# A change to a kernel

A Trainium2 kernel in raw Bass. Each change is traced through the code before it is run; then its result is given, and at the end why.

## The inputs

From the reference program:

~~~python
kernel_name = 'mk_cond_resid_d1_seqx_r2_6301cc'
_drawn_inputs = setup_inputs
def setup_inputs(seed: int=0):
    np.random.seed(seed)
    _w = jnp.asarray
    def _rec_inputs():
        import jax
        import jax.numpy as jnp
        _rk = jax.random.key(seed)
        x = -0.0002928 + 1 * jax.random.normal(jax.random.fold_in(_rk, 1), (8, 512, 512), jnp.float32)
        _lenS = 512 - jax.random.randint(jax.random.fold_in(_rk, 7), (8,), 0, max(1, 512 // 4) + 1, jnp.int32)
        _lenS2 = 512 - jax.random.randint(jax.random.fold_in(_rk, 8), (8,), 0, max(1, 512 // 4) + 1, jnp.int32)
        cond_1024 = 0.0061147 + 1.02565 * jax.random.normal(jax.random.fold_in(_rk, 11), (8, 512), jnp.float32)
        return (x, cond_1024)
    x, cond_1024 = _rec_inputs()
    def _L0_cond_setup():
        import jax, jax.numpy as jnp
        import numpy as np
        D_MODEL = 512
        NUM_HEADS = 16
        HEAD_DIM = D_MODEL // NUM_HEADS
        def _split_heads(t):
            B, S, _ = t.shape
            return t.reshape(B, S, NUM_HEADS, HEAD_DIM).transpose(0, 2, 1, 3)
        key = jax.random.key(seed)
        ks = jax.random.split(key, 8)
        B, S = (4, 512)
        scale = 1.0 / np.sqrt(D_MODEL)
        return {'x': jax.random.normal(ks[0], (B, S, D_MODEL), jnp.float32), 'tokens': jax.random.normal(ks[1], (B, 1, D_MODEL), jnp.float32), 'Wq': jax.random.normal(ks[2], (D_MODEL, D_MODEL), jnp.float32) * scale, 'bq': jnp.zeros((D_MODEL,), jnp.float32), 'Wk': jax.random.normal(ks[3], (D_MODEL, D_MODEL), jnp.float32) * scale, 'bk': jnp.zeros((D_MODEL,), jnp.float32), 'Wv': jax.random.normal(ks[4], (D_MODEL, D_MODEL), jnp.float32) * scale, 'bv': jnp.zeros((D_MODEL,), jnp.float32)}
    _L0_cond_all = _L0_cond_setup()
    _L0_cond_in = {k: v for k, v in _L0_cond_all.items() if k in ('Wq', 'bq', 'Wk', 'bk', 'Wv', 'bv')}
    del _L0_cond_all
    return {'x': x, 'cond_1024': cond_1024, 'L0_cond_Wq': _L0_cond_in['Wq'], 'L0_cond_bq': _L0_cond_in['bq'], 'L0_cond_Wk': _L0_cond_in['Wk'], 'L0_cond_bk': _L0_cond_in['bk'], 'L0_cond_Wv': _L0_cond_in['Wv'], 'L0_cond_bv': _L0_cond_in['bv']}
def setup_inputs(seed=0):
    import zlib
    import numpy as np
    out = dict(_drawn_inputs(seed))
    spreads = {'L0_cond_bq': (0.0, 0.38), 'L0_cond_bk': (0.0, 0.8), 'L0_cond_bv': (0.0, 0.1)}
    factors = {}
    for name, (base, spread) in spreads.items():
        noise = np.random.default_rng([zlib.crc32(name.encode()), seed]).standard_normal(out[name].shape)
        drawn = base * np.exp(spread * noise) if base else spread * noise
        out[name] = jnp.asarray(drawn.astype(out[name].dtype))
    for name, factor in factors.items():
        out[name] = (out[name] * factor).astype(out[name].dtype)
    return out
~~~

## The kernel

This version passes the check below. Parts that the changes do not touch are left out, as marked.

~~~python
from contextlib import ExitStack
import concourse.bass as bass
from concourse import mybir
F32 = mybir.dt.float32
F32R = mybir.dt.float32r
ALU = mybir.AluOpType
ACT = mybir.ActivationFunctionType
AXX = mybir.AxisListType.X
P = 128
B, S, D = 8, 512, 512
H, HD = 16, 32
KC = D // P
G = B * KC
NSLOT = 3
NB = 2
SLOTS = 16
SCALE = float(HD) ** -0.5
FIN = 4
WARM = 3
MAX_LEAD = 9
PROJ = (0, 1, 3, 3, 3, 3, 3, 3, 3, 3, 3, 3, 2, 1, 1, 1)
VALUES_AT = 1
TURN_AT = 9
V_AT, X_AT, Q_HI_AT, K_HI_AT = 4, 5, 10, 16
Q_LO_AT, K_LO_AT = 11, 17
FINISH_AT = (1, 1, 1, 1)
SUMS_AT = (4, 6)
END_Q_HI_AT, END_Q_LO_AT, END_K_HI_AT, END_K_LO_AT, END_V_AT = 4, 5, 10, 11, 16
END_MAXIMA = ((1, 1, 1, 1, 1, 1, 1, 1, 1, 1, 1, 1, 1, 1, 1, 1), (1, 1, 1, 1, 1, 1, 1, 0, 0, 0, 0, 0, 0, 0, 0, 0))
END_VALUES_AT = ((5, 11), (4, 10), (3, 9))
END_TOTALS_AT = ((2, 15), (3, 3), (3, 12))
END_SUMS_AT = 13
LAST_EARLY_AT = 12
END_KEY_SUMS_AT = 504
def cond_attention(nc, xT, condT, wqT, wkT, wvT, biasT, outT):
    with ExitStack() as ctx:
        def sb(name, shape, dt=F32):
            return ctx.enter_context(nc.sbuf_tensor(name, shape, dt))
        def sem(name):
            return ctx.enter_context(nc.semaphore(name))
        Qs = sb("Qs", [P, NSLOT, 4, S], F32R)
        Ks = sb("Ks", [P, NSLOT, 4, S], F32R)
        Pt = sb("Pt", [P, KC, 4, S])
        A = sb("A", [P, 4, S])
        room = nc.sbuf_base
        sb("weights", [P, 6, KC, D])
        Wh = nc.alloc_sbuf_tensor_at("Wh", [P, 3, KC, D], F32R, offset=room)
        Wl = nc.alloc_sbuf_tensor_at("Wl", [P, 3, KC, D], F32R, offset=room + 4 * 3 * KC * D)
        Pt2 = nc.alloc_sbuf_tensor_at("Pt2", [P, KC, 4, S], F32, offset=room)
        A2 = nc.alloc_sbuf_tensor_at("A2", [P, 4, S], F32, offset=room + 4 * KC * 4 * S)
        ends = nc.alloc_sbuf_tensor_at("ends", [P, 4, S], F32, offset=room + 4 * (KC + 1) * 4 * S)
        Xh = sb("Xh", [P, 2, KC, S], F32R)
        Xl = sb("Xl", [P, 2, KC, S], F32R)
        V = sb("V", [P, 2, KC, D])
        xr = sb("xr", [P, 2, S])
        hi = sb("hi", [P, 2, S], F32R)
        lo = sb("lo", [P, 2, S], F32R)
# ... lines 58 to 60 left out
        rc = sb("rc", [P, 16])
        mf = sb("mf", [P, 2, 16])
        mx = sb("mx", [P, 2, 32], F32R)
        mt = sb("mt", [P, 2, 32])
        ones = sb("ones", [P, HD])
# ... lines 66 to 71 left out
        bank = [ctx.enter_context(nc.psum_tensor(f"bank{i}", [P, 512], F32)) for i in range(8)]
        MXB = bank[0:2]
        STB = bank[2:4]
        OB = bank[4:6]
        RB = bank[6:8]
# ... lines 77 to 96 left out
        a_wv = sem("a_wv")
# ... lines 98 to 106 left out
        v_lo = sem("v_lo")
        v_mx = sem("v_mx")
        v_mt = sem("v_mt")
        v_s = sem("v_s")
        v_f = sem("v_f")
        v_mh = sem("v_mh")
        v_ml = sem("v_ml")
        t_tc = sem("t_tc")
        t_tb = sem("t_tb")
        t_pj = sem("t_pj")
        t_vj = sem("t_vj")
        t_mx = sem("t_mx")
        t_st = sem("t_st")
        t_pv = sem("t_pv")
        t_l = sem("t_l")
        wdram = [wqT, wkT, wvT]
        wraw = [Pt[:, i, :, :] for i in range(3)]
        xraw = Pt[:, 3, :, :]
        part = [rr, ot]
        RANGES = ((0, 1), (1, 2), (2, 4))
        turns = {}
        def ring_bank(use):
            return RB[turns[use] % NB]
        def freed(use):
            kind, g = use
            return {"q": (v_lo, 2 * g + 1), "k": (v_lo, 2 * g + 2), "v": (a_v, g + 1)}[kind]
        def v_bank():
            return ring_bank(("v", G - 1))
        def k_bank():
            return ring_bank(("k", G - 1))
        THREE = SLOTS * (G - 3) + 4
        def st_bank(u):
            return (STB + [v_bank()])[(u - THREE) % 3] if u >= THREE else STB[u % 2]
        def o_bank(g):
            return {G - 3: k_bank(), G - 2: OB[1], G - 1: OB[0]}[g] if g >= G - 3 else OB[g % 2]
        def stacked(qk, g):
            return (Xh, Xl)[qk][:, 0, :, :] if g == G - 1 else (Qs, Ks)[qk][:, g % NSLOT, :, :]
        def exponentials(g):
            return Pt2 if g in (G - 3, G - 1) else Pt
        def added_up(g):
            return {G - 3: A2[:, :, :], G - 2: V[:, 0, :, :]}[g] if g >= G - 3 else A[:, :, :]
        def res_rows(g):
            i = g - (G - 4)
            return (hi, lo)[i // 2][:, i % 2, :].bitcast(F32) if i >= 0 else res[:, :]
        def out_rows(g):
            return ends[:, g - (G - 4), :] if g >= G - 4 else ot[:, :]
        def st_unit(g, kc, j):
            return SLOTS * g + 4 * kc + j + 1
        def finished(g, i):
            return FIN * g + i
        def due(t, n, at, ahead, first=0):
            g = t - at // SLOTS + ahead
            return g if n == at % SLOTS and first <= g < G else None
        def tensor_program(e):
            order = []
            def take(use):
                turns[use] = len(order)
                order.append(use)
                if len(order) > NB:
                    e.wait_ge(*freed(order[-1 - NB]))
                return ring_bank(use)
            def x_wait(b, kc):
                if b == 0:
                    e.wait_ge(v_x, kc + 1)
                else:
                    e.wait_ge(p_x, KC * (b - 1) + kc + 1)
            def project_qk(qk, g, n):
# ... lines 174 to 187 left out
                if n == 11:
                    m.then_inc(t_pj, 1)
            def weights_wait(qk, c, i):
                if i == 0:
                    e.wait_ge(a_w, 2 * c + qk + 1)
                elif i == 2 and c < 2:
                    e.wait_ge(v_w, 2 * c + qk + 1)
                elif i == 2:
                    e.wait_ge(p_w, KC + 2 * (c - 2) + qk + 1)
            def warm_up():
                e.wait_ge(v_c, 2)
                for i in range(WARM):
                    e.matmul(MXB[0][:, 0:256], res[:, 0:P], res[:, 0:256], start=True, stop=True)
            def condition(qk, i):
                c0, c1 = RANGES[i]
                if qk == 0 and i == 0:
                    e.wait_ge(d_c, 16)
                if i >= 1:
                    e.wait_ge(a_tc, 2 * (i - 1) + qk + 1)
                for c in range(c0, c1):
                    e.wait_ge(d_w[qk][c], 16)
                for kc in range(KC):
                    m = e.matmul(STB[qk][32 * kc:32 * kc + 32, c0 * P:c1 * P], cT[:, kc, :],
                                 wraw[qk][:, c0:c1, kc * P:(kc + 1) * P], start=True, stop=True)
                m.then_inc(t_tc, 1)
            def condition_sum(qk, i):
                c0, c1 = RANGES[i]
                if qk == 0 and i == 0:
                    e.wait_ge(p_sel, 5)
                else:
                    e.wait_ge(v_tb, 2 * i + qk)
                e.wait_ge(a_tc, 2 * i + qk + 1)
                for c in range(c0, c1):
                    m = e.matmul(OB[0][:, (qk * KC + c) * B:(qk * KC + c + 1) * B], part[qk][:, c * P:(c + 1) * P],
                                 sel[:, 0:B], start=True, stop=True)
                m.then_inc(t_tb, 1)
            def project_v(g, n):
                b, c = divmod(g, KC)
                kc, i = divmod(n, 3)
                use = ("v", g)
                if n == 0:
                    take(use)
                if i == 0 and g == 0:
                    e.wait_ge(p_w, kc + 1)
                if i == 0 and c == 0:
                    x_wait(b, kc)
                x, w = ((Xh, Wh), (Xl, Wh), (Xh, Wl))[i]
                m = e.matmul(ring_bank(use)[:, :], x[:, b % 2, kc, c * P:(c + 1) * P], w[:, 2, kc, :],
                             start=(n == 0), stop=(n == 11))
                if n == 11:
                    m.then_inc(t_vj, 1)
            def project(kind, g, n):
                if kind == "v":
                    project_v(g, n)
                else:
                    project_qk("qk".index(kind), g, n)
            def maxima(u, total=None):
                g, m = divmod(u, SLOTS)
                qc, j = divmod(m, 4)
                sl = g % NSLOT
                q, k = stacked(0, g), stacked(1, g)
                if u >= 2:
                    e.wait_ge(v_mx, u - 1)
                if total is not None:
                    e.wait_ge(v_f, finished(total, 1))
                if m == 0:
                    e.wait_ge(d_st[sl][0], 16 * 3 * (g // NSLOT + 1))
                    e.wait_ge(d_st[sl][1], 16 * 3 * (g // NSLOT + 1))
                e.matmul(MXB[u % 2][:, :], q[0:96, j, qc * P:(qc + 1) * P], k[0:96, j, :],
                         start=True, stop=True).then_inc(t_mx, 1)
            def scores(g, n):
                kc, j = divmod(n, 4)
                q, k = stacked(0, g), stacked(1, g)
                if n == 0:
                    e.wait_ge(d_mr[g % 2], 64 * (g // 2 + 1))
                    if g < NSLOT:
                        e.wait_ge(p_ks, g + 1)
                    if g == G - 1:
                        e.wait_ge(d_ks, 16)
                u = SLOTS * g + n
                if u < 2:
                    e.wait_ge(a_tc, 5 + u)
                elif u < THREE:
                    e.wait_ge(a_e, u - 1)
                elif u < THREE + 2:
                    e.wait_ge(a_e, THREE)
                elif u == THREE + 2:
                    e.wait_ge(a_v, G)
                else:
                    e.wait_ge(a_e, u - 2)
                e.matmul(st_bank(u)[:, :], k[0:98, j, kc * P:(kc + 1) * P], q[0:98, j, :],
                         start=True, stop=True).then_inc(t_st, 1)
            def values(g, chunks):
                b, c = divmod(g, KC)
                if chunks[0] == 0:
                    if g == G - 3:
                        e.wait_ge(v_lo, 2 * G)
                    elif g >= G - 2:
                        e.wait_ge(v_f, finished(g - 3, FIN))
                    elif g >= 2:
                        e.wait_ge(v_f, finished(g - 2, FIN))
                if g == 0:
                    e.wait_ge(v_tb, 6)
                for kc in chunks:
                    if c == 0:
                        e.wait_ge(a_v, KC * b + kc + 1)
                    e.wait_ge(a_e, st_unit(g, kc, 3))
                    for j in range(4):
                        h = 4 * c + j
                        m = e.matmul(o_bank(g)[32 * j:32 * j + 32, :], V[:, b % 2, kc, h * HD:(h + 1) * HD],
                                     exponentials(g)[:, kc, j, :], start=(kc == 0), stop=(kc == KC - 1))
                    m.then_inc(t_pv, 1)
            def totals(g, bk):
                e.wait_ge(v_s, 2 * (g + 1))
                for j in range(4):
                    m = e.matmul(bk[32 * j:32 * j + 32, 0:16], sel[:, :], part_sums[:, g % 2, j, :],
                                 start=True, stop=True)
                m.then_inc(t_l, 1)
            def end_totals(g):
                if g == G - 5:
                    e.wait_ge(v_mx, SLOTS * G - 1)
                else:
                    e.wait_ge(v_f, finished(g - 1, 1))
                totals(g, MXB[0])
            def last_sums(g, bk, parts):
                for kc in parts:
                    if kc < 0:
                        e.wait_ge(p_a, 3 * g + 1)
                    else:
                        e.wait_ge(a_e, st_unit(g, kc, 3))
                    for j in range(4):
                        m = e.matmul(bk[32 * j:32 * j + 32, :], ones[:, :],
                                     added_up(g)[:, j, :] if kc < 0 else exponentials(g)[:, kc, j, :],
                                     start=(kc <= 0), stop=(kc == KC - 1))
                if parts[-1] == KC - 1:
                    m.then_inc(t_l, 1)
            warm_up()
# ... lines 325 to 344 left out
            first = [(k, g, n) for k, g in (("v", 0), ("v", 1), ("v", 2), ("q", 2), ("k", 2)) for n in range(12)]
            done = 0
            for u in range(SLOTS + MAX_LEAD):
                maxima(u)
                if u in (3, 4):
                    condition(u - 3, 2)
                if u in (7, 8):
                    condition_sum(u - 7, 2)
                more = 2 if u < SLOTS else 3
                for k, g, n in first[done:done + more]:
                    project(k, g, n)
                done += more
            for k, g, n in first[done:]:
                project(k, g, n)
            for t in range(G - 3):
                work = [(k, t + 3, n) for k in ("vqk" if t < G - 4 else "qkv") for n in range(12)]
                done = 0
                for n in range(SLOTS):
                    scores(t, n)
                    u = SLOTS * (t + 1) + n + MAX_LEAD
                    maxima(u, t - 2 if n == VALUES_AT + 1 and t >= 2 else None)
                    for k, g, i in work[done:done + PROJ[n]]:
                        project(k, g, i)
                    done += PROJ[n]
                    if n == VALUES_AT and t >= 1:
                        if t >= 2:
                            e.wait_ge(v_mx, u)
                            totals(t - 2, MXB[(u + 1) % 2])
                        values(t - 1, range(KC))
            u = SLOTS * (G - 2) + MAX_LEAD
            for i in range(3):
                t = G - 3 + i
                for n in range(SLOTS):
                    scores(t, n)
                    if i < 2:
                        for _ in range(END_MAXIMA[i][n]):
                            maxima(u)
                            u += 1
                    if n == END_VALUES_AT[i][0]:
                        values(t - 1, (0, 1))
                    if n == END_VALUES_AT[i][1]:
                        values(t - 1, (2, 3))
                    for g in range(3):
                        if (i + 1, n) == END_TOTALS_AT[g]:
                            end_totals(G - 5 + g)
                    if i == 2 and n == END_SUMS_AT:
                        e.wait_ge(v_mx, SLOTS * G)
                        last_sums(G - 2, MXB[1], (-1, 2, 3))
                    if i == 2 and n == LAST_EARLY_AT:
                        values(G - 1, (0, 1))
            e.wait_ge(v_f, finished(G - 3, 1))
            last_sums(G - 1, MXB[0], (0, 1, 2))
            values(G - 1, (2,))
            last_sums(G - 1, MXB[0], (3,))
            values(G - 1, (3,))
        def scalar_program(e):
            def w_hi(qk, c):
                e.wait_ge(d_w[qk][c], 16)
                e.activation(Wh[:, qk, c, :], wraw[qk][:, c, :], ACT.Copy).then_inc(a_w, 1)
            def wv_hi(kc):
                e.wait_ge(d_w[2][kc], 16)
                e.activation(Wh[:, 2, kc, :], wraw[2][:, kc, :], ACT.Copy).then_inc(a_wv, 1)
            def x0_hi(kc):
                e.wait_ge(d_x0[kc], 16)
                e.activation(Xh[:, 0, kc, :], xraw[:, kc, :], ACT.Copy).then_inc(a_x, 1)
            def x_hi(b, kc):
                n = KC * (b - 1) + kc
                e.wait_ge(d_x[n % 2], 16 * (n // 2 + 1))
                if b >= 2 and kc == 0:
                    e.wait_ge(t_pj, 2 * KC * (b - 1))
                    e.wait_ge(t_vj, KC * (b - 1))
                e.activation(Xh[:, b % 2, kc, :], xr[:, n % 2, :], ACT.Copy).then_inc(a_x, 1)
            def copy_part(qk, i):
                c0, c1 = RANGES[i]
                e.wait_ge(t_tc, 2 * i + qk + 1)
                e.activation(part[qk][:, c0 * P:c1 * P], STB[qk][:, c0 * P:c1 * P], ACT.Copy).then_inc(a_tc, 1)
            def qk_hi(qk, g):
                b, c = divmod(g, KC)
                e.wait_ge(t_pj, 2 * g + qk + 1)
                if b == 0:
                    e.wait_ge(v_tb, 2 * min(c, 2) + qk + 1)
                if g >= 1:
                    e.wait_ge(d_st[(g - 1) % NSLOT][qk], 16 * 3 * ((g - 1) // NSLOT + 1))
                e.activation(hi[:, qk, :], ring_bank(("qk"[qk], g))[:, :], ACT.Identity,
                             bias=tb[:, qk, c, b:b + 1]).then_inc(a_hi, 1)
            def v_copy(g):
                b, c = divmod(g, KC)
                e.wait_ge(t_vj, g + 1)
                if b >= 2 and c == 0:
                    e.wait_ge(t_pv, KC * KC * (b - 1))
                e.activation(V[:, b % 2, c, :], ring_bank(("v", g))[:, :], ACT.Copy).then_inc(a_v, 1)
            def exps(g, n):
                kc, j = divmod(n, 4)
                u = SLOTS * g + n
                if n == 0 and g == G - 3:
                    e.wait_ge(t_pj, 2 * G)
                    e.wait_ge(t_vj, G)
                elif j == 0 and g >= 1 and g != G - 3:
                    before = g - 1 if g < G - 3 else g - 2
                    e.wait_ge(t_pv, KC * before + kc + 1)
                    e.wait_ge(p_a, 3 * before + max(kc, 1))
                e.wait_ge(t_st, u + 1)
                e.activation(exponentials(g)[:, kc, j, :], st_bank(u)[:, :], ACT.Exp, scale=SCALE).then_inc(a_e, 1)
# ... lines 448 to 476 left out
            for g in range(3):
                v_copy(g)
            x_hi(1, 2)
            qk_hi(0, 2)
            qk_hi(1, 2)
            for t in range(G):
                for n in range(SLOTS):
                    exps(t, n)
                    if (g := due(t, n, V_AT if t < G - 4 else END_V_AT, 3, 3)) is not None and (t < G - 4 or g == G - 1):
                        v_copy(g)
                    if (g := due(t, n, X_AT, 3, 3)) is not None and g + KC < G:
                        x_hi(g // KC + 1, g % KC)
                    if (g := due(t, n, Q_HI_AT if t < G - 4 else END_Q_HI_AT, 3, 3)) is not None:
                        qk_hi(0, g)
                    if (g := due(t, n, K_HI_AT, 3, 3)) is not None and g < G - 1:
                        qk_hi(1, g)
                    if t == G - 4 and n == END_K_HI_AT:
                        qk_hi(1, G - 1)
        def vector_program(e):
            def w_lo(qk, c):
                e.wait_ge(a_w, 2 * c + qk + 1)
                e.tensor_tensor(Wl[:, qk, c, :], wraw[qk][:, c, :], Wh[:, qk, c, :].bitcast(F32),
                                ALU.subtract).then_inc(v_w, 1)
            def x0_lo(kc):
                e.wait_ge(a_x, kc + 1)
                e.tensor_tensor(Xl[:, 0, kc, :], xraw[:, kc, :], Xh[:, 0, kc, :].bitcast(F32),
                                ALU.subtract).then_inc(v_x, 1)
            def bias(qk, i):
                c0, c1 = RANGES[i]
                e.wait_ge(t_tb, 2 * i + qk + 1)
                if i == 0 and qk == 0:
                    e.wait_ge(v_b2, 1)
                e.tensor_tensor(tb[:, qk, c0:c1, :],
                                OB[0][:, (qk * KC + c0) * B:(qk * KC + c1) * B].rearrange("p (c b) -> p c b", b=B),
                                b2[:, qk, c0:c1].unsqueeze(2).to_broadcast([P, c1 - c0, B]), ALU.add).then_inc(v_tb, 1)
            def qk_lo(qk, g):
                b, c = divmod(g, KC)
                e.wait_ge(a_hi, 2 * g + qk + 1)
                if g >= 1:
                    e.wait_ge(d_st[(g - 1) % NSLOT][qk], 16 * 3 * ((g - 1) // NSLOT + 1))
                e.scalar_tensor_tensor(lo[:, qk, :], ring_bank(("qk"[qk], g))[:, :], tb[:, qk, c, b:b + 1],
                                       hi[:, qk, :].bitcast(F32), ALU.add, ALU.subtract).then_inc(v_lo, 1)
            def row_maxima(u):
                g, m = divmod(u, SLOTS)
                qc, j = divmod(m, 4)
                if m == 0 and g >= 2:
                    e.wait_ge(p_ml, g - 1)
                e.wait_ge(t_mx, u + 1)
                e.reduce_max(mf[:, g % 2, 4 * j + qc:4 * j + qc + 1], MXB[u % 2][:, :], AXX).then_inc(v_mx, 1)
            def last_parts(g):
                e.wait_ge(v_mx, SLOTS * (g + 1))
                e.wait_ge(v_mt, g - 1)
                e.tensor_copy(mx[:, g % 2, 0:16], mf[:, g % 2, :]).then_inc(v_mh, 1)
                e.wait_ge(v_mh, g - (G - 2) + 1)
                e.tensor_tensor(mx[:, g % 2, 16:32], mf[:, g % 2, :], mx[:, g % 2, 0:16].bitcast(F32),
                                ALU.subtract).then_inc(v_ml, 1)
            def maxima_turned(g):
                if g < G - 2:
                    e.wait_ge(p_ml, g + 1)
                else:
                    e.wait_ge(v_ml, g - (G - 2) + 1)
                if g >= 2:
                    e.wait_ge(d_mr[g % 2], 64 * (g // 2))
                e.transpose(mt[:, g % 2, :], mx[:, g % 2, :].bitcast(F32)).then_inc(v_mt, 1)
            def key_sums(g, i):
                if i == 0:
                    e.wait_ge(p_a, 3 * (g + 1))
                    if g >= 2:
                        e.wait_ge(t_l, g - 1)
                e.tensor_reduce(part_sums[:, g % 2, 2 * i:2 * i + 2, :].rearrange("p j n -> p (j n)"),
                                added_up(g)[:, 2 * i:2 * i + 2, :].rearrange("p j (n i) -> p (j n) i", i=32), AXX, ALU.add,
                                apply_transpose=True).then_inc(v_s, 1)
            def sums_inverted(g, bk):
                e.wait_ge(t_l, g + 1)
                if g >= 1:
                    e.wait_ge(v_f, finished(g - 1, FIN))
                e.reciprocal(rc[:, :], bk[:, 0:16]).then_inc(v_f, 1)
            def last_sums_inverted(g, bk):
                e.wait_ge(t_l, g + 1)
                e.wait_ge(v_f, finished(g - 1, FIN))
                e.transpose(rr[:, :], bk[:, :]).then_inc(v_s, 1)
                e.wait_ge(v_s, g + G - 1)
                e.reciprocal(rc[:, :], rr[:, :].rearrange("p (n i) -> p n i", i=32)[:, :, 0]).then_inc(v_f, 1)
            def inverse_turned(g):
                e.wait_ge(v_f, finished(g, 1))
                e.transpose(rr[:, :].rearrange("p (n i) -> p n i", i=32),
                            rc[:, :].unsqueeze(2).to_broadcast([P, 16, 32])).then_inc(v_f, 1)
            def normalised(g):
                O = o_bank(g)
                e.wait_ge(v_f, finished(g, 2))
                e.wait_ge(t_pv, KC * (g + 1))
                e.tensor_tensor(O[:, :], O[:, :], rr[:, :], ALU.mult).then_inc(v_f, 1)
            def added(g):
                O = o_bank(g)
                c = g % KC
                e.wait_ge(v_f, finished(g, 3))
                if g < G - 4:
                    e.wait_ge(d_res, 16 * (g + 1))
                else:
                    e.wait_ge(d_res_last, 64)
                if 1 <= g < G - 4:
                    e.wait_ge(d_out, 16 * g)
                e.scalar_tensor_tensor(out_rows(g), O[:, :], bqk[:, 2, c:c + 1], res_rows(g),
                                       ALU.add, ALU.add).then_inc(v_f, 1)
            e.memset(cT[:, :, :], 0.0).then_inc(v_c, 1)
            e.memset(res[:, 0:256], 0.0).then_inc(v_c, 1)
# ... lines 583 to 592 left out
            for g in (0, 1):
                for qk in (0, 1):
                    bias(qk, g)
                    qk_lo(qk, g)
            for u in range(SLOTS + MAX_LEAD):
                row_maxima(u)
                if u in (7, 8):
                    bias(u - 7, 2)
                if u == SLOTS + 3:
                    maxima_turned(0)
            for qk in (0, 1):
                qk_lo(qk, 2)
            for t in range(G - 3):
                for n in range(SLOTS):
                    row_maxima(SLOTS * (t + 1) + n + MAX_LEAD)
                    if (g := due(t, n, TURN_AT, 1, 1)) is not None:
                        maxima_turned(g)
                    if (g := due(t, n, Q_LO_AT if t < G - 4 else END_Q_LO_AT, 3, 3)) is not None:
                        qk_lo(0, g)
                    if t == G - 4 and n == END_K_LO_AT:
                        qk_lo(1, G - 1)
                    if (g := due(t, n, FINISH_AT[0], -2)) is not None:
                        sums_inverted(g, MXB[(SLOTS + VALUES_AT + 1 + MAX_LEAD) % 2])
                    if (g := due(t, n, FINISH_AT[1], -2)) is not None:
                        inverse_turned(g)
                    if (g := due(t, n, FINISH_AT[2], -2)) is not None:
                        normalised(g)
                    if (g := due(t, n, FINISH_AT[3], -2)) is not None:
                        added(g)
                    if (g := due(t, n, K_LO_AT, 3, 3)) is not None:
                        qk_lo(1, g)
                    if (g := due(t, n, SUMS_AT[0], -1)) is not None:
                        key_sums(g, 0)
                    if (g := due(t, n, SUMS_AT[1], -1)) is not None:
                        key_sums(g, 1)
            def finish(g):
                sums_inverted(g, MXB[0])
                inverse_turned(g)
                normalised(g)
                added(g)
            for u in range(SLOTS * (G - 2) + MAX_LEAD, SLOTS * G):
                row_maxima(u)
                if u == END_KEY_SUMS_AT:
                    key_sums(G - 4, 0)
                    key_sums(G - 4, 1)
                if u % SLOTS == SLOTS - 1:
                    last_parts(u // SLOTS)
                    maxima_turned(u // SLOTS)
            finish(G - 5)
            finish(G - 4)
            key_sums(G - 3, 0)
            key_sums(G - 3, 1)
            finish(G - 3)
            last_sums_inverted(G - 2, MXB[1])
            inverse_turned(G - 2)
            normalised(G - 2)
            added(G - 2)
            last_sums_inverted(G - 1, MXB[0])
            inverse_turned(G - 1)
            normalised(G - 1)
            added(G - 1)
        def pool_program(e):
            def x_lo(b, kc):
                n = KC * (b - 1) + kc
                e.wait_ge(a_x, KC + n + 1)
                e.tensor_tensor(Xl[:, b % 2, kc, :], xr[:, n % 2, :], Xh[:, b % 2, kc, :].bitcast(F32),
                                ALU.subtract).then_inc(p_x, 1)
            def parts(g):
                e.wait_ge(v_mx, SLOTS * (g + 1))
                if g >= 2:
                    e.wait_ge(v_mt, g - 1)
                e.tensor_copy(mx[:, g % 2, 0:16], mf[:, g % 2, :]).then_inc(p_mh, 1)
                e.wait_ge(p_mh, g + 1)
                e.tensor_tensor(mx[:, g % 2, 16:32], mf[:, g % 2, :], mx[:, g % 2, 0:16].bitcast(F32),
                                ALU.subtract).then_inc(p_ml, 1)
            def add(g, kc):
                if kc == 1 and g == G - 3:
                    e.wait_ge(t_pj, 2 * G)
                    e.wait_ge(t_vj, G)
                elif kc == 1 and g == G - 2:
                    e.wait_ge(t_pv, KC * (G - KC))
                elif kc == 1 and g >= 1:
                    e.wait_ge(v_s, 2 * g)
                if kc > 1:
                    e.wait_ge(p_a, 3 * g + kc - 1)
                e.wait_ge(a_e, st_unit(g, kc, 3))
                sums, ex = added_up(g), exponentials(g)
                e.tensor_tensor(sums, ex[:, 0, :, :] if kc == 1 else sums, ex[:, kc, :, :], ALU.add).then_inc(p_a, 1)
            e.memset(sel[:, :], 0.0).then_inc(p_sel, 1)
            for j in range(4):
# ... lines 683 to 685 left out
            e.wait_ge(p_sel, 5)
            for sl in range(NSLOT):
                e.memset(Ks[96:98, sl, :, :].bitcast(F32), -1.0).then_inc(p_ks, 1)
            e.wait_ge(p_ks, NSLOT)
            for kc in range(KC):
                e.wait_ge(a_wv, kc + 1)
                e.tensor_tensor(Wl[:, 2, kc, :], wraw[2][:, kc, :], Wh[:, 2, kc, :].bitcast(F32),
                                ALU.subtract).then_inc(p_w, 1)
            for c in (2, 3):
                for qk in (0, 1):
                    e.wait_ge(a_w, 2 * c + qk + 1)
                    e.tensor_tensor(Wl[:, qk, c, :], wraw[qk][:, c, :], Wh[:, qk, c, :].bitcast(F32),
                                    ALU.subtract).then_inc(p_w, 1)
            x_lo(1, 0)
            x_lo(1, 1)
            parts(0)
            x_lo(1, 2)
            for t in range(G - 3):
                if t >= 1:
                    add(t - 1, 3)
                b, kc = divmod(t + 3, KC)
                if b + 1 < B:
                    x_lo(b + 1, kc)
                parts(t + 1)
                add(t, 1)
                add(t, 2)
            add(G - 4, 3)
            add(G - 3, 1)
            add(G - 3, 2)
            add(G - 3, 3)
            add(G - 2, 1)
        def sync_program(e):
            def w(i, n):
                e.dma_start(wraw[i][:, n, :], wdram[i][n]).then_inc(d_w[i][n], 16)
            def load_x0(kc):
                e.dma_start(xraw[:, kc, :], xT[0, kc * P:(kc + 1) * P, :]).then_inc(d_x0[kc], 16)
            def stack(qk, g):
                sl = g % NSLOT
                dst = stacked(qk, g)
                if g == G - 1:
                    e.wait_ge(t_pj, 2 * (G - KC))
                    e.wait_ge(t_vj, G - KC)
                elif g >= NSLOT and qk == 0:
                    e.wait_ge(t_st, SLOTS * (g - NSLOT + 1))
                e.wait_ge(a_hi, 2 * g + qk + 1)
                for r in ((0, 1), (0, 2))[qk]:
                    e.dma_start(dst[r:96:3, :, :].bitcast(F32),
                                hi[:, qk, :].bitcast(F32)).then_inc(d_st[sl][qk], 16)
                e.wait_ge(v_lo, 2 * g + qk + 1)
                r = (2, 1)[qk]
                e.dma_start(dst[r:96:3, :, :].bitcast(F32),
                            lo[:, qk, :].bitcast(F32)).then_inc(d_st[sl][qk], 16)
            def maxima_rows(g):
                if NSLOT <= g < G - 1:
                    e.wait_ge(t_st, SLOTS * (g - NSLOT + 1))
                e.wait_ge(v_mt, g + 1)
                rows = stacked(0, g)[96:98, :, :].rearrange("h j (q a i) -> h (j q) a i", a=4, i=32)
                for a in range(4):
                    e.dma_start(rows[:, :, a, :].bitcast(F32),
                                mt[32 * a:32 * a + 32, g % 2, :]).then_inc(d_mr[g % 2], 16)
            def load_x(b, kc):
                n = KC * (b - 1) + kc
                if n >= 2:
                    e.wait_ge(p_x, n - 1)
                e.dma_start(xr[:, n % 2, :], xT[b, kc * P:(kc + 1) * P, :]).then_inc(d_x[n % 2], 16)
            def load_res(g):
                b, c = divmod(g, KC)
                if g >= G - 4:
                    for qk in (0, 1):
                        e.wait_ge(d_st[(G - 1) % NSLOT][qk], 16 * 3 * ((G - 1) // NSLOT + 1))
                elif g >= 1:
                    e.wait_ge(v_f, finished(g - 1, FIN))
                e.dma_start(res_rows(g), xT[b, c * P:(c + 1) * P, :]).then_inc(d_res if g < G - 4 else d_res_last, 16)
            def store(g):
                b, c = divmod(g, KC)
                e.wait_ge(v_f, finished(g, FIN))
                e.dma_start(outT[b, c * P:(c + 1) * P, :], out_rows(g)).then_inc(d_out, 16)
            load_x0(0)
# ... lines 764 to 784 left out
            for t in range(G - 3):
# ... lines 786 to 795 left out
                if t == G - 4:
                    e.wait_ge(t_pj, 2 * (G - KC))
                    e.wait_ge(t_vj, G - KC)
                    e.dma_start(Xl[96:98, 0, :, :].bitcast(F32), Ks[96:98, 0, :, :].bitcast(F32)).then_inc(d_ks, 16)
                    stack(0, G - 1)
                maxima_rows(t + 1)
# ... lines 802 to 812 left out
        def _(e):
            tensor_program(e)
        @block.scalar
        def _(e):
            scalar_program(e)
        @block.vector
        def _(e):
            vector_program(e)
        @block.gpsimd
        def _(e):
            pool_program(e)
        @block.sync
        def _(e):
            sync_program(e)
def kernel(x, cond_1024, L0_cond_Wq, L0_cond_bq, L0_cond_Wk, L0_cond_bk, L0_cond_Wv, L0_cond_bv):
# ... lines 828 to 830 left out
    def rows(a):
        return np.ascontiguousarray(np.asarray(a))
    def heads_inner(a):
        a = np.asarray(a)
        return a.reshape(KC, 4, HD, -1).transpose(0, 2, 1, 3).reshape(a.shape)
    def chunks(a):
        return a.reshape(KC, P, KC, P).transpose(2, 1, 0, 3).reshape(KC, P, D)
# ... lines 838 to 847 left out
    args = [nc.dram_tensor(n, a.shape, mybir.dt.from_np(a.dtype), kind="ExternalInput").ap()
            for n, a in arrays.items()]
    out = nc.dram_tensor("outT", (B, D, S), F32, kind="ExternalOutput").ap()
# ... lines 851 to 854 left out
~~~

## The check

Each version is built for the chip and then run in the instruction-level simulator with its race detector on. The run must end, and the outputs must be finite and agree with the reference within bounds. A version can fail by a data race, a semaphore race, a deadlock, NaN or inf, wrong values, a read of memory that it has not written, or a refusal by the build. The simulator fills memory that was never written with NaN and refuses most reads of bytes that still belong to an earlier tile.

## Change 1, to the kernel above

~~~diff
--- before.py
+++ after.py
@@ -25,13 +25,14 @@
 Q_LO_AT, K_LO_AT = 11, 17
 FINISH_AT = (1, 1, 1, 1)
 SUMS_AT = (4, 6)
-END_Q_HI_AT, END_Q_LO_AT, END_K_HI_AT, END_K_LO_AT, END_V_AT = 4, 5, 10, 11, 16
-END_MAXIMA = ((1, 1, 1, 1, 1, 1, 1, 1, 1, 1, 1, 1, 1, 1, 1, 1), (1, 1, 1, 1, 1, 1, 1, 0, 0, 0, 0, 0, 0, 0, 0, 0))
-END_VALUES_AT = ((5, 11), (4, 10), (3, 9))
-END_TOTALS_AT = ((2, 15), (3, 3), (3, 12))
+END_MAXIMA = ((1, 1, 1, 1, 1, 1, 1, 1, 1, 2, 2, 2, 2, 2, 2, 2), (1, 1, 1, 1, 1, 1, 1, 1, 1, 1, 1, 1, 1, 1, 1, 1))
+END_PROJ = ((0, 1, 2, 2, 2, 2, 2, 2, 2, 2, 2, 2, 2, 1, 0, 0), (1, 2, 2, 1, 0, 1, 1, 2, 2, 0, 0, 0, 0, 0, 0, 0))
+END_Q_HI_AT, END_Q_LO_AT, END_K_HI_AT, END_K_LO_AT, END_V_AT = 7, 8, 14, 15, 9
+END_VALUES_AT = ((1, 1), (4, 12), (4, 10), (3, 9))
+END_TOTALS_AT = ((1, 4), (2, 6), (3, 9))
 END_SUMS_AT = 13
+END_KEY_SUMS_AT = 16
 LAST_EARLY_AT = 12
-END_KEY_SUMS_AT = 504
 def cond_attention(nc, xT, condT, wqT, wkT, wvT, biasT, outT):
     with ExitStack() as ctx:
         def sb(name, shape, dt=F32):
@@ -44,11 +45,14 @@
         A = sb("A", [P, 4, S])
         room = nc.sbuf_base
         sb("weights", [P, 6, KC, D])
-        Wh = nc.alloc_sbuf_tensor_at("Wh", [P, 3, KC, D], F32R, offset=room)
-        Wl = nc.alloc_sbuf_tensor_at("Wl", [P, 3, KC, D], F32R, offset=room + 4 * 3 * KC * D)
+        after = room + 4 * 4 * KC * D
+        Wh = nc.alloc_sbuf_tensor_at("Wh", [P, 2, KC, D], F32R, offset=room)
+        Wl = nc.alloc_sbuf_tensor_at("Wl", [P, 2, KC, D], F32R, offset=room + 4 * 2 * KC * D)
+        Wvh = nc.alloc_sbuf_tensor_at("Wvh", [P, KC, D], F32R, offset=after)
+        Wvl = nc.alloc_sbuf_tensor_at("Wvl", [P, KC, D], F32R, offset=after + 4 * KC * D)
         Pt2 = nc.alloc_sbuf_tensor_at("Pt2", [P, KC, 4, S], F32, offset=room)
-        A2 = nc.alloc_sbuf_tensor_at("A2", [P, 4, S], F32, offset=room + 4 * KC * 4 * S)
-        ends = nc.alloc_sbuf_tensor_at("ends", [P, 4, S], F32, offset=room + 4 * (KC + 1) * 4 * S)
+        A2 = nc.alloc_sbuf_tensor_at("A2", [P, 4, S], F32, offset=after)
+        ends = nc.alloc_sbuf_tensor_at("ends", [P, 4, S], F32, offset=after + 4 * KC * D)
         Xh = sb("Xh", [P, 2, KC, S], F32R)
         Xl = sb("Xl", [P, 2, KC, S], F32R)
         V = sb("V", [P, 2, KC, D])
@@ -134,7 +138,7 @@
             return ring_bank(("v", G - 1))
         def k_bank():
             return ring_bank(("k", G - 1))
-        THREE = SLOTS * (G - 3) + 4
+        THREE = SLOTS * (G - 2)
         def st_bank(u):
             return (STB + [v_bank()])[(u - THREE) % 3] if u >= THREE else STB[u % 2]
         def o_bank(g):
@@ -231,8 +235,8 @@
                     e.wait_ge(p_w, kc + 1)
                 if i == 0 and c == 0:
                     x_wait(b, kc)
-                x, w = ((Xh, Wh), (Xl, Wh), (Xh, Wl))[i]
-                m = e.matmul(ring_bank(use)[:, :], x[:, b % 2, kc, c * P:(c + 1) * P], w[:, 2, kc, :],
+                x, w = ((Xh, Wvh), (Xl, Wvh), (Xh, Wvl))[i]
+                m = e.matmul(ring_bank(use)[:, :], x[:, b % 2, kc, c * P:(c + 1) * P], w[:, kc, :],
                              start=(n == 0), stop=(n == 11))
                 if n == 11:
                     m.then_inc(t_vj, 1)
@@ -304,10 +308,8 @@
                                  start=True, stop=True)
                 m.then_inc(t_l, 1)
             def end_totals(g):
-                if g == G - 5:
-                    e.wait_ge(v_mx, SLOTS * G - 1)
-                else:
-                    e.wait_ge(v_f, finished(g - 1, 1))
+                e.wait_ge(v_mx, SLOTS * G)
+                e.wait_ge(v_f, finished(g - 1, 1))
                 totals(g, MXB[0])
             def last_sums(g, bk, parts):
                 for kc in parts:
@@ -356,8 +358,8 @@
                 done += more
             for k, g, n in first[done:]:
                 project(k, g, n)
-            for t in range(G - 3):
-                work = [(k, t + 3, n) for k in ("vqk" if t < G - 4 else "qkv") for n in range(12)]
+            for t in range(G - 4):
+                work = [(k, t + 3, n) for k in "vqk" for n in range(12)]
                 done = 0
                 for n in range(SLOTS):
                     scores(t, n)
@@ -371,26 +373,32 @@
                             e.wait_ge(v_mx, u)
                             totals(t - 2, MXB[(u + 1) % 2])
                         values(t - 1, range(KC))
-            u = SLOTS * (G - 2) + MAX_LEAD
-            for i in range(3):
-                t = G - 3 + i
+            u = SLOTS * (G - 3) + MAX_LEAD
+            for i in range(4):
+                t = G - 4 + i
+                work = [(k, G - 1, n) for k in ("qk", "v", "", "")[i] for n in range(12)]
+                done = 0
                 for n in range(SLOTS):
                     scores(t, n)
-                    if i < 2:
-                        for _ in range(END_MAXIMA[i][n]):
-                            maxima(u)
-                            u += 1
+                    for m in range(END_MAXIMA[i][n] if i < 2 else 0):
+                        maxima(u, t - 2 if i < 2 and n == END_VALUES_AT[i][0] + 1 and m == 0 else None)
+                        u += 1
+                    for k, g, p in work[done:done + END_PROJ[i][n] if i < 2 else 0]:
+                        project(k, g, p)
+                        done += 1
                     if n == END_VALUES_AT[i][0]:
+                        if i < 2:
+                            e.wait_ge(v_mx, u - 1)
+                            totals(t - 2, MXB[u % 2])
                         values(t - 1, (0, 1))
                     if n == END_VALUES_AT[i][1]:
                         values(t - 1, (2, 3))
-                    for g in range(3):
-                        if (i + 1, n) == END_TOTALS_AT[g]:
+                    for g in (1, 2):
+                        if (i - 1, n) == END_TOTALS_AT[g]:
                             end_totals(G - 5 + g)
-                    if i == 2 and n == END_SUMS_AT:
-                        e.wait_ge(v_mx, SLOTS * G)
+                    if i == 3 and n == END_SUMS_AT:
                         last_sums(G - 2, MXB[1], (-1, 2, 3))
-                    if i == 2 and n == LAST_EARLY_AT:
+                    if i == 3 and n == LAST_EARLY_AT:
                         values(G - 1, (0, 1))
             e.wait_ge(v_f, finished(G - 3, 1))
             last_sums(G - 1, MXB[0], (0, 1, 2))
@@ -403,7 +411,7 @@
                 e.activation(Wh[:, qk, c, :], wraw[qk][:, c, :], ACT.Copy).then_inc(a_w, 1)
             def wv_hi(kc):
                 e.wait_ge(d_w[2][kc], 16)
-                e.activation(Wh[:, 2, kc, :], wraw[2][:, kc, :], ACT.Copy).then_inc(a_wv, 1)
+                e.activation(Wvh[:, kc, :], wraw[2][:, kc, :], ACT.Copy).then_inc(a_wv, 1)
             def x0_hi(kc):
                 e.wait_ge(d_x0[kc], 16)
                 e.activation(Xh[:, 0, kc, :], xraw[:, kc, :], ACT.Copy).then_inc(a_x, 1)
@@ -438,7 +446,6 @@
                 u = SLOTS * g + n
                 if n == 0 and g == G - 3:
                     e.wait_ge(t_pj, 2 * G)
-                    e.wait_ge(t_vj, G)
                 elif j == 0 and g >= 1 and g != G - 3:
                     before = g - 1 if g < G - 3 else g - 2
                     e.wait_ge(t_pv, KC * before + kc + 1)
@@ -482,8 +489,10 @@
             for t in range(G):
                 for n in range(SLOTS):
                     exps(t, n)
-                    if (g := due(t, n, V_AT if t < G - 4 else END_V_AT, 3, 3)) is not None and (t < G - 4 or g == G - 1):
+                    if (g := due(t, n, V_AT, 3, 3)) is not None and g < G - 1:
                         v_copy(g)
+                    if t == G - 3 and n == END_V_AT:
+                        v_copy(G - 1)
                     if (g := due(t, n, X_AT, 3, 3)) is not None and g + KC < G:
                         x_hi(g // KC + 1, g % KC)
                     if (g := due(t, n, Q_HI_AT if t < G - 4 else END_Q_HI_AT, 3, 3)) is not None:
@@ -602,9 +611,12 @@
                     maxima_turned(0)
             for qk in (0, 1):
                 qk_lo(qk, 2)
+            u = SLOTS + MAX_LEAD
             for t in range(G - 3):
                 for n in range(SLOTS):
-                    row_maxima(SLOTS * (t + 1) + n + MAX_LEAD)
+                    for _ in range(1 if t < G - 4 else END_MAXIMA[0][n]):
+                        row_maxima(u)
+                        u += 1
                     if (g := due(t, n, TURN_AT, 1, 1)) is not None:
                         maxima_turned(g)
                     if (g := due(t, n, Q_LO_AT if t < G - 4 else END_Q_LO_AT, 3, 3)) is not None:
@@ -612,7 +624,7 @@
                     if t == G - 4 and n == END_K_LO_AT:
                         qk_lo(1, G - 1)
                     if (g := due(t, n, FINISH_AT[0], -2)) is not None:
-                        sums_inverted(g, MXB[(SLOTS + VALUES_AT + 1 + MAX_LEAD) % 2])
+                        sums_inverted(g, MXB[u % 2])
                     if (g := due(t, n, FINISH_AT[1], -2)) is not None:
                         inverse_turned(g)
                     if (g := due(t, n, FINISH_AT[2], -2)) is not None:
@@ -630,15 +642,26 @@
                 inverse_turned(g)
                 normalised(g)
                 added(g)
-            for u in range(SLOTS * (G - 2) + MAX_LEAD, SLOTS * G):
-                row_maxima(u)
-                if u == END_KEY_SUMS_AT:
+            last_parts(G - 2)
+            maxima_turned(G - 2)
+            u0 = SLOTS * (G - 1)
+            for n in range(SLOTS):
+                row_maxima(u0 + n)
+                if n == END_VALUES_AT[1][0]:
+                    sums_inverted(G - 5, MXB[(u0 + n + 1) % 2])
+                if n == END_VALUES_AT[1][0] + 1:
+                    inverse_turned(G - 5)
+                    normalised(G - 5)
+                if n == END_VALUES_AT[1][0] + 2:
+                    added(G - 5)
+                if n == END_KEY_SUMS_AT:
                     key_sums(G - 4, 0)
                     key_sums(G - 4, 1)
-                if u % SLOTS == SLOTS - 1:
-                    last_parts(u // SLOTS)
-                    maxima_turned(u // SLOTS)
-            finish(G - 5)
+            last_parts(G - 1)
+            maxima_turned(G - 1)
+            if END_KEY_SUMS_AT >= SLOTS:
+                key_sums(G - 4, 0)
+                key_sums(G - 4, 1)
             finish(G - 4)
             key_sums(G - 3, 0)
             key_sums(G - 3, 1)
@@ -667,7 +690,6 @@
                                 ALU.subtract).then_inc(p_ml, 1)
             def add(g, kc):
                 if kc == 1 and g == G - 3:
-                    e.wait_ge(t_pj, 2 * G)
                     e.wait_ge(t_vj, G)
                 elif kc == 1 and g == G - 2:
                     e.wait_ge(t_pv, KC * (G - KC))
@@ -689,7 +711,7 @@
             e.wait_ge(p_ks, NSLOT)
             for kc in range(KC):
                 e.wait_ge(a_wv, kc + 1)
-                e.tensor_tensor(Wl[:, 2, kc, :], wraw[2][:, kc, :], Wh[:, 2, kc, :].bitcast(F32),
+                e.tensor_tensor(Wvl[:, kc, :], wraw[2][:, kc, :], Wvh[:, kc, :].bitcast(F32),
                                 ALU.subtract).then_inc(p_w, 1)
             for c in (2, 3):
                 for qk in (0, 1):
~~~

### Trace

1. Hunks in order.
 - Constants: `END_MAXIMA`, new `END_PROJ`, Q/K/V end slots, `END_VALUES_AT` (four pairs), `END_TOTALS_AT`, `END_KEY_SUMS_AT`.
 - SBUF room: `Wh`/`Wl` shrink to two matrices. `Wvh`/`Wvl` are new. `A2` and `ends` are placed from `after`.
 - `THREE` becomes 480 (was 468), which moves the third score bank.
 - `project_v` reads `Wvh`/`Wvl`.
 - `end_totals` waits change.
 - Tensor main loop ends at t=27. The tail is i=0..3 (t=28..31) with projections, totals and maxima. The `END_TOTALS_AT` test becomes `(i - 1, n)`, and `last_sums` loses its `v_mx` wait.
 - Scalar: `wv_hi` target, one wait dropped in `exps`, `v_copy(31)` moved.
 - Vector: maxima counter, bank `u % 2`, finish of 27 moved into the maxima loop, key sums moved.
 - Pool: one wait dropped in `add`, and `Wvl` written.

2. Room layout. 4·4·KC·D = 32768 bytes, so `Wh` (16384) plus `Wl` (16384) fill exactly the span of `Pt2` (4·4·4·512 = 32768). `Wvh` is 8192 bytes at `after`, aliased by `A2` (8192). `Wvl` is aliased by `ends`. The sum is 49152 bytes, equal to "weights". Writers: `wv_hi` writes `Wvh` and the pool writes `Wvl`, guarded by `a_wv` and `p_w` as before. Closed.

3. Are the dropped alias waits safe? `exps(29,0)` keeps `e.wait_ge(t_pj, 2 * G)`, and of the projections only the q/k ones read the `Pt2` bytes. `add(29,1)` keeps `t_vj` 32, and of the projections only the v ones read the `A2` bytes. `ends` is first written by `added(28)`, after `normalised(28)` waited for `t_pv` 116. That increment is issued at t=29, n=12, after the last v projection at n=8, and the Trainium skill's TensorE page states that matmuls complete in program order. Closed.

4. Counts. The tensor main loop ends at maxima u=472. `END_MAXIMA[0]` sums to 9+14=23, giving 473..495. `END_MAXIMA[1]` gives 496..511. The vector counter starts at 25, adds 448 to reach 473, then 23 to reach 496 = `u0`. `END_PROJ` sums to 24 (q and k) and 12 (v). q is done at n=7 and k at n=13, matching `qk_hi` at 7 and 14 and `qk_lo` at 8 and 15. The v projection ends at n=8, before `v_copy(31)` at n=9. For i≥2 the slice `work[done:0]` is on an empty list. The counts agree.

5. Does the projection order alter ring banks? The sequence still ends q31, k31, v31, so v31 takes q31's bank after `v_lo` 63. `o_bank(29)` is k31's bank, written after `v_lo` 64.

6. Third score bank. u=480 and 481 wait for `a_e` 480, so units 478 and 479 are read. u=482 waits for `a_v` 32 and takes `v_bank`. u=483 waits for `a_e` 481, which frees the bank of 480. No overlap.

7. Totals inside the maxima stream. At t=28, n=1, u is 475 on both sides. `totals(26, MXB[1])` follows `v_mx` 474, so row 473 has been read from that bank. `maxima(475, 26)` at n=2 waits for `v_f` finished(26,1). The vector uses `MXB[475 % 2]`. At t=29, n=4, u is 501: `totals(27, MXB[1])` waits for `v_mx` 500, and the vector reads `MXB[(496+5)%2]`, also bank 1. `maxima(501, 27)` waits for finished(27,1). Closed.

8. `values(28, ...)` has c=0 and needs `a_v` 32 for kc=3. It is issued at n=12 of t=29, while `v_copy(31)` sits at scalar n=9 and needs only tensor work through n=9. No cycle there.

9. Are all remaining totals issued? The old test was `(i + 1, n)` with t = 29+i, so its first field equalled t-28. The new loop has t = 28+i, so that field would equal i itself, but the code tests `(i - 1, n) == END_TOTALS_AT[g]` for g in (1, 2).
 - i runs 0..3, so i-1 runs -1..2.
 - g=1: `(2, 6)` is met at i=3, n=6, so `end_totals(28)` is issued at t=31.
 - g=2: `(3, 9)` needs i=4, which never occurs. `end_totals(29)` is never issued.

10. Does the late `end_totals(28)` run? It waits for `v_mx` 512, for finished(27,1) and, through `totals`, for `v_s` 58 from `key_sums(28)`. The vector does that after `maxima_turned(31)` since `END_KEY_SUMS_AT` is 16. It can proceed, and then `t_l` = 29 (groups 0..28).

11. Consequence for `t_l`, which all comes from TensorE.
 - `finish(28)` waits for `t_l` 29 and is met.
 - `key_sums(29)` waits for `t_l` 28 and is met. Its `part_sums` are never multiplied by anything.
 - `last_sums(30, MXB[1], (-1, 2, 3))` at i=3, n=13 increments `t_l` to 30.
 - `sums_inverted(29, MXB[0])` waits for `t_l` 30, which that increment meets. It reads the totals of 28 from `MXB[0]`: finite but wrong, with no racing writer because `last_sums(31)` waits for finished(29,1).
 - `last_sums(31, MXB[0], ...)` completes and raises `t_l` to 31.
 - `last_sums_inverted(30)` waits for `t_l` 31 and passes.
 - `last_sums_inverted(31)` begins with `e.wait_ge(t_l, g + 1)`, that is 32. The tensor program has no increment left.
 The vector queue stops there, and finished(31,4), on which `store(31)` depends, never comes.

12. Could another increment of `t_l` be hidden? Its printed increments are only in `totals` and `last_sums`. The left-out tensor lines 325 to 344 precede the first maxima, before any group's exponentials. An extra increment there would have broken the passing code's exact correspondence of `t_l` g+1 with group g. So the total is 31 against a wait of 32.

13. Could a race be met first? `last_sums(30)` on `MXB[1]` lost its own `v_mx` wait, but `end_totals(28)` at n=6 of the same t waited for `v_mx` 512 on the same queue. `added(27)` now lies before `maxima_turned(31)` and needs `d_res` 448. The tail of `sync_program` (lines 802 to 812) is left out, so whether `load_res(27)` comes before or after `maxima_rows(31)` cannot be seen. A bad order there would also be a hang, not a race.

14. Weighing. Layout, banks and projection order hold. The shifted test `(i - 1, n)` loses one of the 32 increments of `t_l`. Wrong totals for group 29 are produced on the way, but the run never reaches a comparison of outputs: the final vector wait for `t_l` 32 cannot be met on any schedule. The forecast is a hang.

Verdict before the run: it deadlocks (chance of passing: 3 in 100).

### Result

The version deadlocked.

~~~text
DeadlockException: Deadlock detected!
simulate(): machine quiescent with 5 timeline(s) still parked — deadlock:
  Core 0: DVE is stuck at I-8063 (EventSemaphore, just before kernel.py:566): t_l (Sem165) is 31 and must be >= 32. Everything found on this core that adds to it has run; PE I-4536 (Matmult, kernel.py:321) is the last in program order.
  Core 0: PL is stuck at I-9353 (EventSemaphore, just after kernel.py:702): barrier_Pool_Activation_PE_DVE_SP_gather (Sem96) is 2 and must be >= 4. DVE I-9348 (Drain, just after kernel.py:588) would add 1, but comes 9 instructions after I-8063, where DVE is stuck; 1 more instruction would add to it.
  Core 0: SP is stuck at I-9337 (DMACopy, kernel.py:784): v_f (Sem155) is 124 and must be >= 128. DVE I-8066 (Reciprocal, kernel.py:568) would add 1, but comes 2 instructions after I-8063, where DVE is stuck; 3 more instructions would add to it.
  Core 0: ACT is stuck at I-9345 (EventSemaphore, just after kernel.py:454): barrier_Pool_Activation_PE_DVE_SP_release (Sem97) is 0 and must be >= 1. PL I-9354 (EventSemaphore) would add 4, but comes 1 instruction after I-9353, where PL is stuck.
  Core 0: PE is stuck at I-9347 (EventSemaphore, just after kernel.py:301): barrier_Pool_Activation_PE_DVE_SP_release (Sem97) is 0 and must be >= 1. PL I-9354 (EventSemaphore) would add 4, but comes 1 instruction after I-9353, where PL is stuck.
~~~

## Trying a fix

Step 9 found the shifted test `(i - 1, n)`, and step 11 its result: DVE waits in `last_sums_inverted(31)` for `t_l` 32, while the last matmul at line 321 leaves it at 31. The missing increment belongs to `end_totals(29)`; `END_TOTALS_AT` must be compared with `i`.

~~~diff
--- before.py
+++ after.py
@@ -395,5 +395,5 @@
                         values(t - 1, (2, 3))
                     for g in (1, 2):
-                        if (i - 1, n) == END_TOTALS_AT[g]:
+                        if (i, n) == END_TOTALS_AT[g]:
                             end_totals(G - 5 + g)
                     if i == 3 and n == END_SUMS_AT:
~~~

`end_totals(28)` falls at t=30, n=6 and `end_totals(29)` at t=31, n=9, so `t_l` reaches 32 in group order. The first waits on `key_sums(28)`, which needs no later scores; the second on `key_sums(29)`, behind `finish(28)`, whose `t_pv` 116 comes at t=29. Bank 0 is free after `v_mx` 512. A race in the last groups' normalisation, or a bad order in the left-out sync tail, remains a small risk. Chance of passing: 90 in 100.

The patched version passed the check.

The patched version passed in the simulator and was not run on a chip. The patch cures the fault: it issues the missing `end_totals(29)` and puts `end_totals(28)` at t=30 instead of t=31. It gives up nothing of the change, and the only waits it adds are those inside the call `end_totals(29)`. The pass shows that neither the race nor the bad order in the sync tail, which the forecast left open as a small risk, stops the run.

## Why change 1 failed

The deciding rule is the code's own count: a wait for at least a count can be met only if the increments that the program issues add up to that count, here one `t_l` increment of 1 for each of the 32 groups. Before the change the test `(i + 1, n)` ran with t = 29+i over all three table entries, and each first field was 2 or 3, reached at i=1 or i=2. A chip (not run) would hang too: the Trainium skill's page on debugging hangs names unsatisfiable semaphore waits as a cause.

The trace in hindsight. The forecast of a hang was right. Steps 9 and 11 decided it, and they hold.

Step 12 rested on left-out tensor lines. The message settles it, since every increment found had run. Step 13 left the order of the last loads in `sync_program` open; `v_f` at 124 shows that group 27 was finished and that no hang came there.

The wrong totals that step 11 predicts for group 29 were not observed, because the run ended before any comparison of outputs. They follow from the same missing call. The patched version issues `end_totals(29)`, and its outputs agreed with the reference within bounds.

To carry over. When a tail loop gains a trip and a schedule table is matched against a shifted loop index, list every index value the test can reach against every table entry, then recount the increments of the semaphore they feed against its last wait.
